# A change to a kernel

A Trainium2 kernel in raw Bass. Each change is traced through the code before it is run; then its result is given, and at the end why.

## The inputs

From the reference program:

~~~python
kernel_name = 'mk_flamingo_gated_d2_seqx_r8_9332f6'
~~~

The reference program's inputs, by name, type and shape:

~~~text
x: float32 [16, 128, 128]
ctx_512: float32 [16, 77, 64]
g_xattn: float32 [2]
g_ffn: float32 [2]
L0_xattn_Wq: float32 [128, 128]
L0_xattn_Wkv: float32 [256, 64]
L0_xattn_Wo: float32 [128, 128]
L0_ffn_gate_w: float32 [128, 8]
L0_ffn_w1: float32 [8, 128, 512]
L0_ffn_w2: float32 [8, 512, 128]
L1_xattn_Wq: float32 [128, 128]
L1_xattn_bq: float32 [128]
L1_xattn_Wk: float32 [64, 128]
L1_xattn_bk: float32 [128]
L1_xattn_Wv: float32 [64, 128]
L1_xattn_bv: float32 [128]
L1_xattn_Wo: float32 [128, 128]
L1_xattn_bo: float32 [128]
L1_ffn_Wr: float32 [8, 128]
L1_ffn_br: float32 [8]
L1_ffn_W1: float32 [8, 512, 128]
L1_ffn_b1: float32 [8, 512]
L1_ffn_W2: float32 [8, 128, 512]
L1_ffn_b2: float32 [8, 128]
L1_ffn_gamma: float32 [128]
L1_ffn_beta: float32 [128]
~~~

## The kernel

This version passes the check below. Parts that the changes do not touch are left out, as marked.

~~~python
from contextlib import ExitStack
import concourse.bass as bass
from concourse import mybir
F32 = mybir.dt.float32
I32 = mybir.dt.int32
U32 = mybir.dt.uint32
BF16 = mybir.dt.bfloat16
ALU = mybir.AluOpType
ACT = mybir.ActivationFunctionType
AX = mybir.AxisListType
P = 128
B = 16
D = 128
# ... lines 14 to 17 left out
HD = D // H
# ... lines 19 to 22 left out
SCALE = HD ** -0.5
# ... lines 24 to 26 left out
ROW = D + 1 + 8
NT = 39
UN = 4
G = 4
NC = 3
KC = 27
KS = 25
SL = 32
M = G * SL
# ... lines 36 to 41 left out
class Step:
    def __init__(self, c, i=None):
        self.c, self.i = c, i
    def back(self, n):
        return Step(self.c - n, self.i)
    def at(self, mult, add=0):
        v = self.c * mult + add
        return v if self.i is None else self.i * (UN * mult) + v
    def lap(self, n, mult, add=0):
        v = (self.c // n) * mult + add
        return v if self.i is None else self.i * (UN // n * mult) + v
    def slot(self, n):
        return self.c % n
class Stage:
    def __init__(self, sem, n, every=1, base=0):
        self.sem, self.n, self.every, self.base = sem, n, every, base
    def wait(self, eng, b, k=None):
        v = b.lap(self.every, self.n, self.base + (self.n if k is None else k))
        if not isinstance(v, int) or v > self.base:
            eng.wait_ge(self.sem, v)
class Ring:
# ... lines 63 to 67 left out
    def wait(self, eng, b):
        r = b.slot(UN)
        v = b.lap(UN, self.per, self.per + self.done[r])
        if not isinstance(v, int) or v > self.done[r]:
            eng.wait_ge(self.sems[r], v)
def pipeline(eng, n, lead, deep, step):
    for s in range(n + deep):
        step(Step(s))
def build(nc, a, out):
    ctx = ExitStack()
    with ctx:
        def sb(name, shape, dt=F32):
            return ctx.enter_context(nc.sbuf_tensor(name, shape, dt))
        def sem(name):
            return ctx.enter_context(nc.semaphore(name))
        x = sb("x", [P, B * D])
        xfa = sb("xfa", [P, B, ROW])
# ... lines 85 to 106 left out
        xn = [sb(f"xn{r}", [P, D]) for r in range(2)]
        xnT = sb("xnT", [P, T])
        stats = [sb(f"stats{r}", [P, 6]) for r in range(2)]
        mv = sb("mv", [P, UN, 2])
        rstd = sb("rstd", [P, 4, 2])
        mx = [sb(f"mx{r}", [P, H]) for r in range(2)]
# ... lines 113 to 119 stand in the diff
        oh = sb("oh", [P, 4, E])
        mb = sb("mb", [P, 2, E], BF16)
        cum = sb("cum", [P, E], BF16)
        gap = sb("gap", [P, B])
        gexp = sb("gexp", [P, B])
        gden = sb("gden", [P, B])
        w01 = sb("w01", [P, B * 2])
        w01g = sb("w01g", [P, B * 2])
        rk = sb("rk", [P, 2, E])
# ... lines 129 to 155 left out
        ob = [sb(f"ob{r}", [P, 2, D]) for r in range(UN)]
# ... lines 157 to 163 left out
        ident = sb("ident", [P, P])
# ... lines 165 to 167 left out
        less = sb("less", [P, G, SL], BF16)
        keep = sb("keep", [M, NC, G * HD])
        keep_v = sb("keep_v", [M, NC, G, G * HD])
        of_head = sb("of_head", [P, 7 * G])
        rows = sb("rows", [P, G, G])
        mask = sb("mask", [P, G])
        wide = sb("wide", [P, 512], BF16)
# ... lines 175 to 186 left out
        zero_row = sb("zero_row", [P, ROW])
        g_in = sb("g_in", [P, 4])
        tg = sb("tg", [P, 4])
# ... lines 190 to 211 left out
        bank = [banks[:, 512 * i:512 * (i + 1)] for i in range(8)]
        xg_dram = nc.dram_tensor("xg_rows", [E * REGION, ROW], F32, kind="Internal").ap()
        o_dram = [nc.dram_tensor(f"o_rows{l}", [NPAIR + NT * P, D], F32, kind="Internal").ap() for l in range(2)]
        ld = {k: sem("ld_" + k) for k in
              ("x0", "x1", "x2", "x3", "ctx", "w0", "g0", "w1", "wa1", "wa2", "wb1", "wb2", "bias")}
# ... lines 217 to 223 stand in the diff
        def tell(eng, name):
            eng.sem_inc(told[name], 1)
        def hear(eng, name):
            eng.wait_ge(told[name], 1)
        def say(ins, name):
# ... lines 229 to 231 left out
            def link(ins):
                counts[name] += 1
                ins.then_inc(own[name], 1)
                eng.wait_ge(own[name], counts[name])
            return link
# ... lines 237 to 243 stand in the diff
            {k: Stage(both[k], n, 1, l * n * (NT if k in per_tile else 0 if k == "cmb" else B)) for k, n in ONE.items()}
            | {k: Stage(both[k], n, 2, l * n * (B // 2 - (k == "cu"))) for k, n in PAIR.items()}
            for l in range(2)]
        l_row = [sem(f"l_row{g}") for g in range(len(L_LOADS))]
        l_sum, l_mv, l_rs = sem("l_sum"), sem("l_mv"), sem("l_rs")
        l_nq, l_add = sem("l_nq"), sem("l_add")
        l_nrm, l_gam, l_res = sem("l_nrm"), sem("l_gam"), sem("l_res")
        l_store, l_bet = sem("l_store"), sem("l_bet")
        def rings(name, per, n):
            sems = [sem(f"{name}{r}") for r in range(UN)]
            return [Ring(sems, per, l * n) for l in range(2)]
        s_xg = rings("s_xg", 16, NT)
        s_os = rings("s_os", 16, NT)
        s_ob = rings("s_ob", 32, B)[0]
# ... lines 258 to 263 left out
        def seq(b):
            return slice(b.c * D, (b.c + 1) * D)
        def live(b):
            return 0 <= b.c < B
        def steps(step, more=lambda s: None):
            for s in range(B + 2):
                step(Step(s))
# ... lines 271 to 280 left out
        def live_pair(b):
            return b.c % 2 == 1 and live(b)
        def chosen(s):
            if s.c >= B:
                return THIRD if s.c == B else None
            return s.back(6) if live_pair(s.back(6)) else None
        def placed(s):
            if s.c > B:
                return THIRD
            return s.back(7) if live_pair(s.back(7)) else None
        LAST, PRIOR, THIRD, FOURTH = Step(B - 1), Step(B - 3), Step(B - 5), Step(B - 7)
        LOGITS, COUNT = 2 * T, 2 * T + 2 * E
# ... lines 293 to 312 left out
        def _(sp):
# ... lines 314 to 336 left out
            def attention():
                S = layers[1]
                for c in range(B):
                    s = Step(c)
                    S["cmb"].wait(sp, s.back(UN))
                    for k in range(2):
                        sp.dma_start(ob[s.slot(UN)][:, k, :], o_dram[0][k * NTOK + c * T:k * NTOK + (c + 1) * T, :])\
                            .then_inc(s_ob[s.slot(UN)], 16)
            def load_tiles(l):
# ... lines 346 to 351 left out
                def tile(t):
# ... lines 353 to 358 left out
                    sp.dma_start(xg[t.slot(UN)][:, :], xg_dram[bass.ds(r, P), :]).then_inc(s_xg[l][t.slot(UN)], 16)
# ... lines 360 to 362 left out
            for e in range(E):
                sp.dma_start(xg_dram[e * REGION:e * REGION + P, :], zero_row[:, :]).then_inc(s_zero, 16)
# ... lines 365 to 369 left out
            layers[1]["ex"].wait(sp, Step(B - 1))
# ... lines 371 to 388 left out
        def _(pool):
            link = linker(pool, "pool")
            def fill(out_, pattern, base, mult, keep=ALU.not_equal, value=1.0):
                link(pool.affine_select(out=out_, in_=out_, compare_op=keep, fill=value, base=base,
                                        pattern=pattern, channel_multiplier=mult))
            def iota(out_, pattern, base, mult):
                pool.iota(out_, pattern=pattern, base=base, channel_multiplier=mult,
                          allow_small_or_imprecise_dtypes=True).then_inc(own["pool"], 1)
                counts["pool"] += 1
            link(pool.memset(wide[:, :], 1.0))
            tell(pool, "wide")
            link(pool.memset(ident[:, :], 0.0))
            fill(ident[:, :], [[-1, P]], 0, 1)
            tell(pool, "ident")
            link(pool.memset(rows[:, :, :], 1.0))
            fill(rows[:, :, :], [[-HD, G], [-32, G]], 0, 1, ALU.is_ge, 0.0)
            fill(rows[:, :, :], [[HD, G], [32, G]], HD - 1, -1, ALU.is_ge, 0.0)
            link(pool.memset(zero_row[:, :], 0.0))
            tell(pool, "rows")
            link(pool.memset(keep[:, :, :], 1.0))
            for lo, hi, first in ((0, 1, 0), (1, NC, KC - KS)):
                part_ = keep[:, lo:hi, :].rearrange("p c (j d) -> p c j d", j=G)
                fill(part_, [[0, hi - lo], [-SL, G], [0, HD]], -first, 1, ALU.is_ge, 0.0)
                fill(part_, [[0, hi - lo], [SL, G], [0, HD]], KC - 1, -1, ALU.is_ge, 0.0)
            link(pool.tensor_copy(keep_v[:, :, :, :], keep[:, :, :].unsqueeze(2).to_broadcast([M, NC, G, G * HD])))
            link(pool.memset(kz[:, :, :, :].rearrange("p b c (j k) -> p (b c j) k", j=G)[:, :, KC:SL], 0.0))
            tell(pool, "keep")
            link(pool.memset(mhalf[:, :], -0.5))
            link(pool.tensor_copy(identb[:, :], ident[:, :]))
            pair = ident[:, :].rearrange("p (g a j) -> p g a j", g=G, a=8)
# ... lines 419 to 421 left out
            link(pool.tensor_tensor(four, pair[:, :, 0, :], pair[:, :, 1, :], ALU.add))
            link(pool.tensor_tensor(two, four[:, 0:2, :], four[:, 2:4, :], ALU.add))
            link(pool.tensor_tensor(one, two[:, 0, :], two[:, 1, :], ALU.add))
            link(pool.memset(less[:, :, :], 0.0))
            link(pool.tensor_scalar(less[:, :, 0:KC], one.unsqueeze(2).to_broadcast([P, G, KC]), -1.0, None, ALU.mult))
            for r in range(2):
                link(pool.memset(mxp[r][:, :], 0.0))
            tell(pool, "less")
            def constants():
# ... lines 431 to 447 left out
                link(pool.tensor_copy(xfa[:, :, D], tok[:, :]))
                tell(pool, "consts")
            def rsqrt(stage_, b, out_, tmp, var, exp_):
                apart(pool)
                pool.tensor_scalar(tmp, var, EPS, None, ALU.add).then_inc(stage_.sem, 1)
                stage_.wait(pool, b, 1)
                pool.tensor_tensor(out_, tmp, exp_, ALU.pow).then_inc(stage_.sem, 1)
            def attention(l):
                S = layers[l]
                def scatter(b, j, ks=(0, 1)):
                    at = b.c - 1 + j
                    for k in ks:
                        pool.indirect_dma_start(
# ... lines 461 to 466 stand in the diff
                    pool.tensor_tensor(cum[:, :], cum[:, :], mb[:, 0, :], ALU.add).then_inc(cu.sem, 1)
                    cu.wait(pool, b, 1)
                    pool.tensor_tensor(cum[:, :], cum[:, :], mb[:, 1, :], ALU.add).then_inc(cu.sem, 1)
                def placed_rows(b):
                    S["f4"].wait(pool, b)
                    S["f2"].wait(pool, b)
# ... lines 473 to 492 stand in the diff
                        two = mv[:, s.slot(UN):s.slot(UN) + 2, :]
                        S["ln1"].wait(pool, of)
                        S["xn"].wait(pool, s.back(1))
                        rsqrt(rs, of, r_, eps_, two[:, :, 1], mhalf[:, 0:2])
                        rs.wait(pool, of, 2)
                        pool.tensor_tensor(q_, two[:, :, 0], r_, ALU.mult).then_inc(rs.sem, 1)
                        rs.wait(pool, of, 3)
                        pool.tensor_scalar(nq, q_, -1.0, None, ALU.mult).then_inc(rs.sem, 1)
                    if placed(s):
                        counted(placed(s))
                    for b, js in ((b8, (0,)), (b9, (1,))):
                        if live_pair(b) and s.c < B:
# ... lines 505 to 522 left out
            def scatter_tiles(l):
                S = layers[l]
                def tile(t):
# ... lines 526 to 528 left out
                    pool.indirect_dma_start(
                        out=o_dram[l], in_=o_sb[t.slot(UN)][:, :], in_offset=None,
                        out_offset=bass.IndirectOffsetOnAxis(ap=ids[t.slot(UN)][:, :], axis=0),
                    ).then_inc(s_os[l][t.slot(UN)], 16)
                pipeline(pool, NT, UN, 0, tile)
                for r in range(UN):
                    pool.wait_ge(s_os[l][r], s_os[l].done[r] + 16 * len(range(r, NT, UN)))
            def more(s):
# ... lines 537 to 542 stand in the diff
                scatter_tiles(l)
            def finish(b):
                pool.wait_ge(l_nrm, b + 1)
                pool.tensor_tensor(nrm[:, b, :], nrm[:, b, :], gam[:, :], ALU.mult).then_inc(l_gam, 1)
                if b not in L_ADDS:
                    pool.wait_ge(l_gam, b + 1)
                    pool.tensor_tensor(res[:, b, :], nrm[:, b, :], x[:, b * D:(b + 1) * D], ALU.add).then_inc(l_res, 1)
            pool.wait_ge(l_bet, 1)
            for n, (lo, hi) in enumerate(L_GROUPS):
                eps_, r_ = (lrs[:, k, lo:hi] for k in range(2))
                pool.wait_ge(l_mv, hi)
                pool.tensor_scalar(eps_, lmv[:, lo:hi, 1], EPS, None, ALU.add).then_inc(l_rs, 1)
# ... lines 555 to 561 left out
        def _(pe):
# ... lines 563 to 565 left out
            def tr(out_, in_, n, idn=ident):
                return pe.transpose(out_, in_, idn[0:n, 0:n])
            def unread(o, n):
                for _ in range(n):
                    mm(o, wide[:, 0:P], wide[:, 0:o.shape[1]])
# ... lines 571 to 573 left out
            def vals(l, b, o):
                cols = wv[l][:, :].rearrange("p (g j d) -> p g j d", g=G, j=G)
                for c in range(NC):
                    rows32 = ctxT[:, b * KL + c * KS:b * KL + c * KS + SL]
                    for j in range(G):
                        ins = mm(o[SL * j:SL * (j + 1), c * G * HD:(c + 1) * G * HD], rows32, cols[:, :, j, :])
# ... lines 580 to 582 left out
            def both_hear(*names):
                for n in names:
                    hear(pe, n)
            def set_up():
                hear(pe, "wide")
                unread(bank[1][:, :], 10)
                hear(pe, "ident")
# ... lines 590 to 592 left out
                say(tr(bank[0][0:C, 2 * P:3 * P], wkv_nat[:, 1, :], P), "wT")
# ... lines 594 to 599 left out
                hear(pe, "w")
                hear(pe, "ctxS0")
                keys(0, 0, bank[5], "a")
                keys(0, 0, bank[0], "d")
                for g in (1, 2):
                    hear(pe, f"ctxS{g}")
                    keys(0, g, bank[5 + g])
                say(tr(bank[3][:, 0:P], w_nat[:, 1, :], P), "woT")
# ... lines 608 to 625 left out
            def attention(l):
# ... lines 627 to 648 left out
                def scores(b):
                    S["mx"].wait(pe, b)
                    S["qe"].wait(pe, Step(min(b.c + 1, B - 1)))
# ... lines 652 to 662 left out
                def less_max(b):
                    S["mtc"].wait(pe, b)
                    for g in (2, 3, 0, 1):
                        rows32 = slice(32 * g, 32 * g + 32)
                        mm(score_bank(g)[0:M, 0:NC * T], less[rows32, :, :],
# ... lines 668 to 675 left out
                def values(b, o):
                    for c in range(NC):
                        for g in range(G):
                            ins = mm(o[32 * g:32 * g + 32, 0:T], v_s[:, b.c, c, 32 * g:32 * g + 32],
                                     probs[b.slot(2)][g][:, c * T:(c + 1) * T], c == 0, c == NC - 1)
                    ins.then_inc(S["pv"].sem, 1)
                def more_values(s):
                    if late_batch(s.c) is not None:
                        if late_batch(s.c) == VE:
                            hear(pe, "kzd0_2")
                        pe.wait_ge(v_kept, late_batch(s.c))
                        if chosen(s):
                            S["f3"].wait(pe, chosen(s), 1)
                        if placed(s):
                            S["f4"].wait(pe, placed(s), 1)
                        vals(0, late_batch(s.c), bank[7][:, 288:])
                def weights(b):
                    for c in range(NC):
                        for g in range(G):
                            ins = mm(bank[6][32 * g:32 * g + 32, T:2 * T], keep[:, c, :],
                                     probs[b.slot(2)][g][:, c * T:(c + 1) * T], c == 0, c == NC - 1)
                    ins.then_inc(S["pv"].sem, 1)
                def logits(b, o):
                    if b.c == 1:
                        pe.wait_ge(ld["g0"], 16 * 3)
                    S["c2"].wait(pe, b)
                    S["f3"].wait(pe, b.back(2), 1)
                    for j in range(2):
                        ins = mm(o[:, LOGITS + E * j:LOGITS + E * (j + 1)], xfT[:, j * P:(j + 1) * P], gate[l][:, :])
                    ins.then_inc(S["lg"].sem, 1)
# ... lines 706 to 711 left out
                def turn_rows(b, o):
                    S["f2"].wait(pe, b)
                    for j in range(2):
                        ins = tr(o[:, j * P:(j + 1) * P], xfa[:, b.c - 1 + j, 0:D], P)
                    ins.then_inc(S["t2"].sem, 1)
                def ranks(b, s):
                    S["f3"].wait(pe, b, 7)
                    S["cu"].wait(pe, b.back(2))
                    S["f4"].wait(pe, b.back(2), 1)
                    if live_pair(s.back(5)):
                        S["c2"].wait(pe, s.back(5))
                    if l == 0 and b.c == 1:
                        hear(pe, "consts")
# ... lines 725 to 729 left out
                    mm(r1, onesb[:, :], cum[:, :], False, True).then_inc(S["rk"].sem, 1)
                def step(s):
                    b1, b2, b3, b4, b5 = (s.back(n) for n in (1, 2, 3, 4, 5))
                    if live(b2):
                        if b2.c == 0:
                            upper_scores(b2)
                        lower_scores(b2)
# ... lines 737 to 747 stand in the diff
                        logits(THIRD, bank[7])
                    if live(b2):
                        turn_max(b2)
                        scores(b2)
                        less_max(b2)
                    if live(s):
                        S["xn"].wait(pe, s)
                        tr(bank[4][:, NC * T:NC * T + P], xn[s.slot(2)][:, :], P).then_inc(S["t1"].sem, 1)
                    if live(b3):
                        project(b3)
                    if live_pair(b5) and s.c < B:
                        if placed(s):
                            S["f4"].wait(pe, placed(s), 1)
# ... lines 761 to 765 left out
                    if live_pair(b4):
                        if l == 0:
                            pe.wait_ge(v_kept, min(s.c + 1, B))
                        if chosen(s):
                            S["f3"].wait(pe, chosen(s), 1)
                        if placed(s):
                            S["f4"].wait(pe, placed(s), 1)
                        turn_rows(b4, bank[7])
                    if live(b1) and b1.c > 0:
                        upper_scores(b1)
                def tail():
                    weighted(LAST)
                    weights(LAST)
# ... lines 779 to 781 left out
                    if l == 0:
                        pe.wait_ge(ld["w1"], 16 * len(LATE))
                        tr(bank[1][:, 0:E], wr_nat[:, :], E)
                        say(tr(bank[1][:, E:E + FC * E], b1_in[:, :], FC * E), "gate1")
# ... lines 786 to 792 left out
                    ranks(PRIOR, Step(B - 1))
# ... lines 794 to 801 left out
                    ranks(LAST, Step(B - 1))
# ... lines 803 to 805 left out
                    if l == 0:
                        S["f4"].wait(pe, LAST, 1)
# ... lines 808 to 815 left out
            def experts(l):
# ... lines 817 to 823 left out
                def step(s):
                    t1, t2 = s.back(1), s.back(2)
                    if tile_live(s):
                        s_xg[l].wait(pe, s)
                        S["xtc"].wait(pe, s.back(1))
                        tr(bank[0][:, 0:P], xg[s.slot(UN)][:, 0:D], P).then_inc(S["xt"].sem, 1)
# ... lines 830 to 839 left out
                    if tile_live(t2):
                        S["oc"].wait(pe, t2.back(2))
# ... lines 842 to 844 left out
                        for c in range(FC):
                            S["act"].wait(pe, t2, c + 1)
                            ins = mm(bk[:, 0:D], hidT[t2.slot(2)][:, c * P:(c + 1) * P],
# ... lines 848 to 851 left out
            for l in range(2):
# ... lines 853 to 857 left out
                hear(pe, f"tiles{l}")
                if l == 0:
                    for g in range(3):
                        hear(pe, f"kza1_{g}")
# ... lines 862 to 864 left out
                if l == 0:
                    for b in range(8):
                        vals(1, b, bank[3 + b // 4][:, b % 4 * NC * G * HD:])
                    S["oc"].wait(pe, Step(NT - 1))
                    unread(bank[0][:, :], 30)
        @block.scalar
        def _(act):
# ... lines 872 to 874 left out
            def masked(l, g, js, src, half=""):
                hear(act, f"k{l}_{g}{half}")
                r = k_rows(g)
                for j in js:
                    dst, n = k_of(r, j)
                    link(act.activation(dst, windows(src[:, :], n), ACT.Identity,
                                        scale=mask[:, j:j + 1], bias=zero_row[:, 0:1]))
                tell(act, f"kza{l}_{g}")
            def set_up():
                for g in range(3):
                    hear(act, f"ctxT{g}")
# ... lines 886 to 888 left out
                say(act.activation(tg[:, :], g_in[:, :], ACT.Tanh), "tg")
                hear(act, "rows")
                hear(act, "mask")
                masked(0, 0, (0, 1), bank[5], "a")
            def more(l):
                def first(s):
                    if s == 0:
                        hear(act, "woT")
                        say(copy(wo[0][:, :], bank[3][:, 0:P]), "woS")
# ... lines 898 to 904 left out
            def attention(l):
                S = layers[l]
                def exps(b, g, n):
                    S["st"].wait(act, b, n)
                    act.activation(probs[b.slot(2)][g][:, :], bank[(4, 5, 0, 1)[g]][0:M, 0:NC * T], ACT.Exp)\
                        .then_inc(S["ex"].sem, 1)
                def normed(s):
                    S["rs1"].wait(act, Step(s.c | 1))
                    S["t1"].wait(act, s.back(2))
                    r = s.slot(2)
                    act.activation(xn[r][:, :], x[:, seq(s)], ACT.Identity, scale=rstd[:, 1, r:r + 1],
                                   bias=rstd[:, 3, r:r + 1]).then_inc(S["xn"].sem, 1)
                def copied(b, o):
                    S["lg"].wait(act, b.back(2))
                    copy(xfT[:, :], o[:, 0:2 * P]).then_inc(S["c2"].sem, 1)
                def step(s):
                    b1, b2, b3, b4 = (s.back(n) for n in (1, 2, 3, 4))
                    if live(s) and s.c == 1:
                        normed(s)
                    if live(b1):
                        S["q"].wait(act, b1)
                        S["st"].wait(act, b3)
                        if l == 0:
                            ins = act.activation(q_s[b1.slot(2)][:, :], bank[5][:, NC * T:NC * T + P], ACT.Copy, scale=SCALE)
                        else:
                            ins = act.activation(q_s[b1.slot(2)][:, :], bank[5][:, NC * T:NC * T + P], ACT.Identity,
                                                 scale=SCALE, bias=bqs[:, :])
                        ins.then_inc(S["qe"].sem, 1)
                    if live(s) and s.c != 1:
                        normed(s)
                    if live(b2):
# ... lines 936 to 941 stand in the diff
                        if live(s):
                            S["t1"].wait(act, s)
                        exps(b2, 0, 3)
                        exps(b2, 1, 4)
                    if live(s):
# ... lines 947 to 949 left out
                    if live_pair(b4):
                        S["t2"].wait(act, b4)
                        copied(b4, bank[7])
                def tail():
# ... lines 954 to 958 left out
                    S["t2"].wait(act, LAST)
                    copied(LAST, bank[6])
                    if l == 0:
                        masked(1, 1, range(G), bank[4])
                        masked(1, 2, range(G), bank[0])
                        hear(act, "gate1")
                        copy(gate[1][:, :], bank[1][:, 0:E])
                        say(copy(b1_cols[:, :], bank[1][:, E:E + FC * E]), "gate1S")
# ... lines 967 to 969 left out
                    hear(act, f"gap{l}")
                    say(act.activation(gexp[:, :], gap[:, :], ACT.Exp), f"gexp{l}")
                    if l == 0:
                        act.activation(preload[:, 0:1], zero_row[:, 0:1], ACT.Gelu_apprx_tanh)
                return step, tail
            def experts(l):
# ... lines 976 to 978 left out
                def step(s):
                    if tile_live(s):
                        S["xt"].wait(act, s)
                        S["m1"].wait(act, s.back(2))
                        copy(xgT[s.slot(2)][:, :], bank[0][:, 0:P]).then_inc(S["xtc"].sem, 1)
                    t = s.back(1)
                    if tile_live(t):
                        S["m1"].wait(act, t)
                        S["m2"].wait(act, t.back(2))
                        bk, hid = bank[1 + t.slot(2)], hidT[t.slot(2)]
                        if l == 0:
                            act.activation(hid[:, :], bk[:, :], func).then_inc(S["act"].sem, FC)
                        else:
                            act.reg_load(c_reg[t.slot(UN)], r_col[0:1, bass.ds(t.at(1), 1)])
                            e4 = act.snap(c_reg[t.slot(UN)], min_val=0, max_val=(E - 1) * FC)
                            for c in range(FC):
                                act.activation(hid[:, c * P:(c + 1) * P], bk[:, c * P:(c + 1) * P], func,
                                               bias=b1_cols[:, bass.ds(e4 + c, 1)]).then_inc(S["act"].sem, 1)
                return step
            set_up()
            for l in range(2):
                if l == 1:
                    hear(act, "late")
                step, tail = attention(l)
                steps(step, more(l))
                tail()
                if l == 1:
                    hear(act, "cols")
                    hear(act, "gate1S")
                pipeline(act, NT, 8, 1, experts(l))
                if l == 0:
                    act.activation(preload[:, 1:2], zero_row[:, 0:1], ACT.Exp)
            for n, (lo, hi) in enumerate(L_GROUPS):
                act.wait_ge(l_nq, n + 1)
                for b in range(lo, hi):
                    act.activation(nrm[:, b, :], mix[:, b, :], ACT.Identity, scale=lrs[:, 1, b:b + 1],
                                   bias=lrs[:, 3, b:b + 1]).then_inc(l_nrm, 1)
        @block.vector
        def _(_dve):
# ... lines 1018 to 1023 left out
            def masked(g, js, src, half=""):
                hear(dve, f"k0_{g}{half}")
                r = k_rows(g)
                for j in js:
                    dst, n = k_of(r, j)
                    link(dve.tensor_scalar(dst, windows(src[:, :], n), mask[:, j:j + 1], None, ALU.mult))
                tell(dve, f"kzd0_{g}")
            def values_kept(b, src):
                dve.tensor_tensor(v_s[:, b, :, :].rearrange("p c (g j d) -> p (c g) j d", g=G, j=G),
                                  src[:, 0:NC * G * HD].rearrange("p (q d) -> p q d", d=HD).unsqueeze(2)
                                  .to_broadcast([M, NC * G, G, HD]),
                                  keep_v[:, :, :, :].rearrange("p c g (j d) -> p (c g) j d", j=G), ALU.mult)\
                    .then_inc(v_kept, 1)
            def set_up():
# ... lines 1038 to 1041 left out
                tell(dve, "ones")
                hear(dve, "wT")
# ... lines 1044 to 1046 left out
                tell(dve, "w")
                hear(dve, "rows")
                link(dve.tensor_reduce(mask[:, :], rows[:, :, :], AX.X, ALU.max))
                tell(dve, "mask")
            def more(l):
                def first(s):
                    if s == 0:
                        masked(0, (2, 3), bank[0], "d")
                        hear(dve, "keep")
# ... lines 1056 to 1066 left out
            def late():
                link(dve.tensor_copy(bo_3[0:1, :], bo_in[0:1, :]))
                for p in (slice(32, 33), slice(64, 65)):
                    link(dve.tensor_copy(bo_hi[p, 0, :], bo_in[p, :]))
                    link(dve.tensor_tensor(bo_res[p, :], bo_in[p, :], bo_hi[p, 0, :], ALU.subtract))
                    if p.start == 32:
                        link(dve.tensor_copy(bo_3[p, :], bo_res[p, :]))
                    else:
                        link(dve.tensor_copy(bo_hi[p, 1, :], bo_res[p, :]))
                        link(dve.tensor_tensor(bo_3[p, :], bo_res[p, :], bo_hi[p, 1, :], ALU.subtract))
                link(dve.tensor_scalar(bqs[:, :], bq[:, :], SCALE, None, ALU.mult))
                link(dve.tensor_scalar(gam[:, :], gam[:, :], tg[:, 3:4], None, ALU.mult))
                link(dve.tensor_scalar(bet[:, :], bet[:, :], tg[:, 3:4], None, ALU.mult))
                tell(dve, "late")
            def norm_stats(stage_, b, src, st_, mv_, k0):
                apart(dve)
                dve.bn_stats(st_, src).then_inc(stage_.sem, 1)
                stage_.wait(dve, b, k0 + 1)
                apart(dve)
                dve.bn_aggr(mv_, st_).then_inc(stage_.sem, 1)
            def attention(l):
                S = layers[l]
# ... lines 1089 to 1101 stand in the diff
                    S["rs1"].wait(dve, Step((n.c | 1) - UN))
                    norm_stats(S["ln1"], n, x[:, seq(n)], stats[n.slot(2)][:, :], mv[:, n.slot(UN), :], 0)
                def maxima(b):
                    r = b.slot(2)
                    S["mp"].wait(dve, b.back(2))
                    for n, g in enumerate((2, 0)):
# ... lines 1108 to 1116 left out
                    if l == 0 and b.c == 0:
                        hear(dve, "less")
                    dve.tensor_copy(hi, m).then_inc(S["mp"].sem, 1)
                    S["mp"].wait(dve, b, 1)
                    dve.tensor_tensor(by_group(mxp[r], G), m, hi, ALU.subtract).then_inc(S["mp"].sem, 1)
                def read_logits(b, o):
                    f3, raw = S["f3"], o[:, LOGITS:LOGITS + 2 * E].rearrange("p (j e) -> p j e", j=2)
                    S["lg"].wait(dve, b)
                    if l == 0:
                        dve.tensor_copy(lg[:, :, :], raw).then_inc(f3.sem, 1)
                    else:
                        dve.tensor_tensor(lg[:, :, :], raw, bc3(br[:, :], 2), ALU.add).then_inc(f3.sem, 1)
                def choose(b):
                    f3, first = S["f3"], b.c - 1
                    taken_ = xfa[:, first:first + 2, D + 1:D + 3].bitcast(U32)
                    if l == 0 and b.c == 1:
                        hear(dve, "consts")
                    f3.wait(dve, b, 1)
                    for j in range(2):
                        dve.max(top[:, first + j, :], lg[:, j, :]).then_inc(f3.sem, 1)
                    f3.wait(dve, b, 3)
                    for j in range(2):
                        dve.max_index(xfa[:, first + j, D + 1:D + 9].bitcast(U32), top[:, first + j, :], lg[:, j, :])\
                            .then_inc(f3.sem, 1)
                    f3.wait(dve, b, 5)
                    S["f4"].wait(dve, b.back(2))
                    ohv = oh[:, :, :].rearrange("p (j k) e -> p j k e", k=2)
                    dve.tensor_tensor(ohv, iota8[:, :].unsqueeze(1).unsqueeze(1).to_broadcast([P, 2, 2, E]),
                                      taken_.unsqueeze(3).to_broadcast([P, 2, 2, E]), ALU.is_equal).then_inc(f3.sem, 1)
                    f3.wait(dve, b, 6)
                    S["cu"].wait(dve, b.back(2))
                    dve.tensor_tensor(mb[:, :, :], ohv[:, :, 0, :], ohv[:, :, 1, :], ALU.add).then_inc(f3.sem, 1)
                def read_ranks(b):
                    S["rk"].wait(dve, b)
                    dve.tensor_tensor(rk[:, :, :], bank[7][:, 272:288].rearrange("p (j e) -> p j e", j=2),
                                      bc3(regoff[:, :], 2), ALU.add).then_inc(S["f4"].sem, 1)
                def place(b):
                    f4, c = S["f4"], b.c
                    f4.wait(dve, b, 1)
                    dve.tensor_tensor(pick[:, :, :].rearrange("p (j k) e -> p k j e", k=2),
                                      oh[:, :, :].rearrange("p (j k) e -> p k j e", k=2),
                                      rk[:, :, :].unsqueeze(1).to_broadcast([P, 2, 2, E]), ALU.mult)\
                        .then_inc(f4.sem, 1)
                    f4.wait(dve, b, 2)
                    with nc.allow_low_precision(reason="row numbers, exact in float32 and int32"):
                        dve.tensor_reduce(slots[:, c - 1:c + 1, :].rearrange("p j k -> p (j k)"), pick[:, :, :],
                                          AX.X, ALU.add).then_inc(f4.sem, 1)
                def divided(b, o):
# ... lines 1165 to 1170 left out
                    dve.tensor_tensor(ons[:, :], o[:, 0:T], den[:, :], ALU.mult).then_inc(rc.sem, 1)
                def residual(b):
                    S["wo"].wait(dve, b)
                    dve.scalar_tensor_tensor(x[:, seq(b)], bank[6][:, 2 * T:3 * T], tg[:, l:l + 1], x[:, seq(b)],
                                             ALU.mult, ALU.add).then_inc(S["x2"].sem, 1)
                def row_stats(b):
                    f1 = S["f1"]
                    S["x2"].wait(dve, b)
                    S["f2"].wait(dve, b.back(2))
                    for j in range(2):
                        dve.bn_stats(fstats[:, j, :], x[:, seq(b.back(1 - j))]).then_inc(f1.sem, 1)
                    for j in range(2):
                        f1.wait(dve, b, j + 1)
                        dve.bn_aggr(fmv[:, j, :], fstats[:, j, :]).then_inc(f1.sem, 1)
                def step(s):
                    b2, b3 = s.back(2), s.back(3)
                    if s.c == 0:
                        stats_of(s)
                        stats_of(Step(1))
                    if live(b2):
                        maxima(b2)
                    if live(b3):
                        S["pv"].wait(dve, b3)
                        divided(b3, bank[6])
                    if placed(s):
                        if chosen(s):
                            S["lg"].wait(dve, chosen(s))
# ... lines 1198 to 1203 left out
                    if l == 0 and late_batch(s.c - 1) is not None:
                        dve.wait_ge(v_made, late_batch(s.c - 1) + 1)
                        if live_pair(s.back(5)):
                            S["c2"].wait(dve, s.back(5))
                        values_kept(late_batch(s.c - 1), bank[7][:, 288:])
                    if live(Step(s.c + 2)):
                        stats_of(Step(s.c + 2))
                    if live(b3):
                        if l == 0 and b3.c == 0:
                            hear(dve, "tg")
                        residual(b3)
                    if live_pair(b3):
                        row_stats(b3)
# ... lines 1217 to 1223 stand in the diff
                def tail():
                    divided(LAST, bank[5])
                    S["lg"].wait(dve, PRIOR)
                    read_logits(PRIOR, bank[7])
                    residual(LAST)
# ... lines 1229 to 1238 left out
            def route(l):
                tt, ts = dve.tensor_tensor, dve.tensor_scalar
                def total(out_, in_):
                    link(dve.tensor_reduce(out_, in_, AX.X, ALU.add))
                hear(dve, f"count{l}")
# ... lines 1244 to 1246 left out
                link(tt(cmp8[:, :, :], bc3(tE[:, :], E), lt8[:, :, :], ALU.mult))
                total(cE[:, :], cmp8[:, :, :])
                link(dve.scalar_tensor_tensor(dA[:, :], tE[:, :], float(-P), region7[:, :], ALU.mult, ALU.add))
                link(tt(dB[:, :], region7[:, :], nE[:, :], ALU.subtract))
                link(tt(dB[:, 0:E - 1], dB[:, 0:E - 1], nE[:, 1:E], ALU.add))
                link(tt(t8a[:, :, :], inner(iotat[:, :], E), bc3(cE[:, :], NT), ALU.is_ge))
                link(tt(t8b[:, :, :], t8a[:, :, :], bc3(dA[:, :], NT), ALU.mult))
                total(t_up[:, :], t8b[:, :, :])
                link(tt(t8b[:, :, :], t8a[:, :, :], bc3(dB[:, :], NT), ALU.mult))
                total(t_end[:, :], t8b[:, :, :])
                link(tt(t_up[:, :], t_up[:, :], first_row[:, :], ALU.add))
                link(dve.scalar_tensor_tensor(t_row[:, :], t_end[:, :], nE[:, 0:1], t_up[:, :], ALU.add, ALU.min))
                link(dve.tensor_copy(r_row[:, :], t_row[:, :]))
                tell(dve, f"rowsT{l}")
                total(t_e[:, :], t8a[:, :, :])
                link(ts(t_ec[:, :], t_e[:, :], float(E - 1), None, ALU.min))
                link(ts(r_exp[:, :], t_ec[:, :], float(F), None, ALU.mult))
                link(dve.scalar_tensor_tensor(t_valid[:, :], t_row[:, :], iotap[:, :], t_up[:, :], ALU.add, ALU.is_ge))
                link(tt(t_alt[:, :], t_valid[:, :], altbase[:, :], ALU.mult))
                link(tt(t_alt[:, :], altbase[:, :], t_alt[:, :], ALU.subtract))
                tell(dve, f"tiles{l}")
                if l == 1:
                    link(ts(r_col[:, :], t_ec[:, :], float(FC), None, ALU.mult))
                    tell(dve, "cols")
            def gate_gaps(l):
                link(dve.tensor_tensor(gap[:, :], top[:, :, 1], top[:, :, 0], ALU.subtract))
                tell(dve, f"gap{l}")
            def gate_weights(l):
                tt, ts = dve.tensor_tensor, dve.tensor_scalar
                hear(dve, f"gexp{l}")
                wv_ = w01[:, :].rearrange("p (b k) -> p b k", k=2)
                link(ts(gden[:, :], gexp[:, :], 1.0, None, ALU.add))
                link(dve.reciprocal(wv_[:, :, 0], gden[:, :]))
                link(tt(wv_[:, :, 1], wv_[:, :, 0], gexp[:, :], ALU.mult))
            def experts(l):
                S = layers[l]
                w_reg = [dve.alloc_register(f"w_expert{l}_{k}") for k in range(UN)]
                def step(s):
                    if tile_live(s):
                        dve.reg_load(w_reg[s.slot(UN)], r_exp[0:1, bass.ds(s.at(1), 1)])
                        e = dve.snap(w_reg[s.slot(UN)], min_val=0, max_val=(E - 1) * F)
                        S["m1"].wait(dve, s.back(2))
                        apart(dve)
                        dve.tensor_copy(w1s[s.slot(2)][:, :], wa1[:, bass.ds(e, F)]).then_inc(S["wc"].sem, 1)
                    t = s.back(1)
                    if tile_live(t):
                        r, idt = t.slot(UN), S["id"]
# ... lines 1294 to 1297 left out
                        dve.tensor_scalar(idf[:, 0:1], xg[r][:, D + 1:D + 2].bitcast(U32), t_e[:, one], float(NTOK),
                                          ALU.not_equal, ALU.mult).then_inc(idt.sem, 1)
                        idt.wait(dve, t, 1)
                        dve.tensor_tensor(idf[:, 1:2], idf[:, 0:1], xg[r][:, D:D + 1], ALU.add).then_inc(idt.sem, 1)
                        idt.wait(dve, t, 2)
                        dve.tensor_scalar(ids[r][:, :], idf[:, 1:2], t_valid[:, one], t_alt[:, one],
                                          ALU.mult, ALU.add).then_inc(idt.sem, 1)
                    t = s.back(2)
                    if tile_live(t):
# ... lines 1307 to 1309 left out
                        o, src = o_sb[t.slot(UN)][:, :], bank[5 + t.slot(2)][:, 0:D]
                        if l == 0:
                            ins = dve.tensor_copy(o, src)
                        else:
                            e = dve.snap(w_reg[t.slot(UN)], min_val=0, max_val=(E - 1) * F)
                            ins = dve.tensor_tensor(o, src, b2_rows[:, bass.ds(e, D)], ALU.add)
                        ins.then_inc(S["oc"].sem, 1)
                    if l == 0 and 2 <= s.c < 6:
                        kept_from((s.c + 10,), bank[7][:, (s.c - 2) * NC * G * HD:], B + 4 + s.c - 2)
                    if s.c == 6:
                        gate_weights(l)
                    if l == 0 and s.c == 8:
                        dve.wait_ge(ld["w1"], 16 * len(LATE))
# ... lines 1323 to 1328 stand in the diff
                link(dve.memset(cum[:, :], 0.0))
                step, tail = attention(l)
                steps(step, more(l))
                tail()
                S = layers[l]
                S["f4"].wait(dve, LAST)
# ... lines 1335 to 1340 left out
                else:
                    dve.wait_ge(ld["bias"], 16)
# ... lines 1343 to 1347 left out
                else:
                    xv = x[:, :].rearrange("p (b d) -> p b d", b=B)
                    link(dve.tensor_tensor(xv, xv, bet[:, :].unsqueeze(1).to_broadcast([P, B, D]), ALU.add))
                    dve.sem_inc(l_bet, 1)
            def shift(n):
                lo, hi = L_GROUPS[n]
                dve.wait_ge(l_rs, 2 * n + 2)
                dve.scalar_tensor_tensor(lrs[:, 3, lo:hi], lmv[:, lo:hi, 0], -1.0, lrs[:, 1, lo:hi],
                                         ALU.mult, ALU.mult).then_inc(l_nq, 1)
            def add(b):
                dve.wait_ge(l_gam, b + 1)
                dve.tensor_tensor(res[:, b, :], nrm[:, b, :], x[:, b * D:(b + 1) * D], ALU.add).then_inc(l_add, 1)
            for b in range(B + 1):
                if b < B:
                    dve.wait_ge(l_row[[b < hi for lo, hi in L_LOADS].index(True)], 32)
                    dve.scalar_tensor_tensor(mix[:, b, :], obx[:, 0, b, :], w01[:, 2 * b:2 * b + 1],
                                             xfa[:, b, 0:D], ALU.mult, ALU.add).then_inc(l_sum, 1)
# ... lines 1365 to 1367 left out
                if b < B:
                    dve.wait_ge(l_sum, 3 * b + 1)
                    dve.scalar_tensor_tensor(mix[:, b, :], obx[:, 1, b, :], w01[:, 2 * b + 1:2 * b + 2],
                                             mix[:, b, :], ALU.mult, ALU.add).then_inc(l_sum, 1)
# ... lines 1372 to 1376 left out
                for c in L_ADDS:
                    hi = [h for l_, h in L_GROUPS if c < h][0]
                    if b == min(hi + 5 + c % 2, B):
                        add(c)
# ... lines 1381 to 1399 left out
~~~

## The check

Each version is built for the chip and then run in the instruction-level simulator with its race detector on. The run must end, and the outputs must be finite and agree with the reference within bounds. A version can fail by a data race, a semaphore race, a deadlock, NaN or inf, wrong values, a read of memory that it has not written, or a refusal by the build. The simulator fills memory that was never written with NaN and refuses most reads of bytes that still belong to an earlier tile.

## Change 1, to the kernel above

~~~diff
--- before.py
+++ after.py
@@ -113,7 +113,7 @@
         mxp = [sb(f"mxp{r}", [P, P], BF16) for r in range(2)]
         fstats = sb("fstats", [P, 2, 6])
         fmv = sb("fmv", [P, 2, 2])
-        frs = sb("frs", [P, 2, 2])
+        frs = sb("frs", [P, 2, 3])
         xfT = sb("xfT", [P, 2 * T])
         lg = sb("lg", [P, 2, E])
         top = sb("top", [P, B, 8])
@@ -217,7 +217,7 @@
         const = sem("const")
         own = {e: sem("own_" + e) for e in ("pool", "dve", "act", "pe")}
         told = {k: sem("m_" + k) for k in
-                ("wide", "ident", "rows", "keep", "less", "consts", "tg", "wT", "w", "mask", "ones", "woT", "woS", "late", "gate1", "gate1S", "cols",
+                ("wide", "ident", "rows", "keep", "less", "consts", "tg", "wT", "w", "mask", "ones", "woT", "woS", "late", "w01g", "gate1", "gate1S", "cols",
                  "k0_0a", "k0_0d") + tuple(f"{k}{g}" for k in ("ctxT", "ctxS") for g in range(3)) + tuple(
                     f"{k}{l}_{g}" for l in range(2) for k, n in (("k", 3), ("kzd", 3), ("kza", 3))
                     for g in range(n)) + tuple(f"{k}{l}" for l in range(2) for k in ("count", "rowsT", "tiles", "gap", "gexp"))}
@@ -237,7 +237,7 @@
         ONE = dict(cmb=2, ln1=2, xn=1, t1=1, c1=1, q=1, qe=1, sc=4, mx=2, mp=2, mt=1, mtc=1, st=4, ex=4,
                    pv=2, rc=2, wo=1, x2=1,
                    xt=1, xtc=1, id=3, wc=1, m1=1, act=FC, m2=1, oc=1)
-        PAIR = dict(rs1=4, f1=4, rs2=2, f2=2, t2=1, c2=1, lg=1, f3=7, rk=1, f4=3, cu=2)
+        PAIR = dict(rs1=4, f1=4, rs2=3, f2=2, t2=1, c2=1, lg=1, f3=7, rk=1, f4=3, cu=2)
         both = {k: sem(f"s_{k}") for k in ONE | PAIR}
         per_tile = ("xt", "xtc", "id", "wc", "m1", "act", "m2", "oc")
         layers = [
@@ -461,6 +461,10 @@
                             out=xg_dram, in_=xfa[:, at, :], in_offset=None,
                             out_offset=bass.IndirectOffsetOnAxis(ap=slots[:, at, k:k + 1], axis=0),
                         ).then_inc(s_sc[b.c // 2 % 2], 16)
+                def first_row_added(n):
+                    s_ob.wait(pool, n)
+                    pool.scalar_tensor_tensor(x[:, seq(n)], ob[n.slot(UN)][:, 0, :], w01g[:, 2 * n.c:2 * n.c + 1],
+                                              x[:, seq(n)], ALU.mult, ALU.add).then_inc(S["cmb"].sem, 1)
                 def counted(b):
                     cu = S["cu"]
                     S["rk"].wait(pool, b)
@@ -473,20 +477,22 @@
                 def deviations(b):
                     S["f1"].wait(pool, b)
                     rsqrt(S["rs2"], b, frs[:, :, 1], frs[:, :, 0], fmv[:, :, 1], mhalf[:, 0:2])
+                    S["rs2"].wait(pool, b, 2)
+                    pool.scalar_tensor_tensor(frs[:, :, 2], fmv[:, :, 0], -1.0, frs[:, :, 1], ALU.mult, ALU.mult)\
+                        .then_inc(S["rs2"].sem, 1)
                 def step(s):
                     b4, b8, b9 = (s.back(n) for n in (4, 8, 9))
                     if live_pair(b4):
                         deviations(b4)
-                    if live_pair(b4) and b4.c < B - 3:
-                        S["rs2"].wait(pool, b4)
-                        for j in range(2):
-                            pool.tensor_scalar(xfa[:, b4.c - 1 + j, 0:D], x[:, seq(b4.back(1 - j))], fmv[:, j, 0:1],
-                                               frs[:, j, 1:2], ALU.subtract, ALU.mult).then_inc(S["f2"].sem, 1)
                     if s.c == B:
                         placed_rows(FOURTH.back(2))
                         scatter(FOURTH.back(2), 1)
                     if s.c == B + 1:
                         scatter(FOURTH, 1)
+                    if l == 1:
+                        for n in ((0, 1, 2) if s.c == 0 else (s.c + 2,)):
+                            if live(Step(n)):
+                                first_row_added(Step(n))
                     if live(s) and s.c % 2 == 0:
                         rs, of = S["rs1"], Step(s.c + 1)
                         eps_, r_, q_, nq = (rstd[:, k, :] for k in range(4))
@@ -537,6 +543,8 @@
                 if s == 0:
                     constants()
             for l in range(2):
+                if l == 1:
+                    hear(pool, "w01g")
                 step, tail = attention(l)
                 steps(step, more if l == 0 else lambda s: None)
                 tail()
@@ -737,11 +745,11 @@
                     if live(b3):
                         weighted(b3)
                         values(b3, bank[6])
+                    if live(b3):
+                        weights(b3)
                     if live(b1):
                         S["c1"].wait(pe, b1)
                         mm(bank[5][:, NC * T:NC * T + P], wq[l][:, :], xnT[:, :]).then_inc(S["q"].sem, 1)
-                    if live(b3):
-                        weights(b3)
                     if placed(s):
                         ranks(placed(s), s)
                     if s.c == B:
@@ -936,6 +944,11 @@
                         S["mt"].wait(act, b2)
                         S["st"].wait(act, b3)
                         copy(mxs[:, :], bank[3][:, W:W + T // 2].bitcast(BF16)).then_inc(S["mtc"].sem, 1)
+                        if live_pair(b4) and b4.c < B - 3:
+                            S["rs2"].wait(act, b4)
+                            for j in range(2):
+                                act.activation(xfa[:, b4.c - 1 + j, 0:D], x[:, seq(b4.back(1 - j))], ACT.Identity,
+                                               scale=frs[:, j, 1:2], bias=frs[:, j, 2:3]).then_inc(S["f2"].sem, 1)
                         S["pv"].wait(act, b2.back(2))
                         exps(b2, 2, 1)
                         exps(b2, 3, 2)
@@ -1089,13 +1102,9 @@
                 def stats_of(n):
                     if l == 1:
                         cm = S["cmb"]
-                        s_ob.wait(dve, n)
-                        for k in range(2):
-                            if k:
-                                cm.wait(dve, n, 1)
-                            dve.scalar_tensor_tensor(x[:, seq(n)], ob[n.slot(UN)][:, k, :],
-                                                     w01g[:, 2 * n.c + k:2 * n.c + k + 1], x[:, seq(n)],
-                                                     ALU.mult, ALU.add).then_inc(cm.sem, 1)
+                        cm.wait(dve, n, 1)
+                        dve.scalar_tensor_tensor(x[:, seq(n)], ob[n.slot(UN)][:, 1, :], w01g[:, 2 * n.c + 1:2 * n.c + 2],
+                                                 x[:, seq(n)], ALU.mult, ALU.add).then_inc(cm.sem, 1)
                         cm.wait(dve, n, 2)
                     elif n.c % 4 == 0:
                         dve.wait_ge(ld[f"x{n.c // 4}"], 16)
@@ -1217,7 +1226,7 @@
                     if chosen(s):
                         choose(chosen(s))
                 def normalised(b):
-                    S["rs2"].wait(dve, b)
+                    S["rs2"].wait(dve, b, 2)
                     for j in range(2):
                         dve.tensor_scalar(xfa[:, b.c - 1 + j, 0:D], x[:, seq(b.back(1 - j))], fmv[:, j, 0:1],
                                           frs[:, j, 1:2], ALU.subtract, ALU.mult).then_inc(S["f2"].sem, 1)
@@ -1323,6 +1332,7 @@
                         late()
                     if l == 0 and s.c == 10:
                         link(dve.tensor_scalar(w01g[:, :], w01[:, :], tg[:, 2:3], None, ALU.mult))
+                        tell(dve, "w01g")
                 return step
             set_up()
             for l in range(2):
~~~

### Trace

1. The diff, hunk by hunk.
- `frs` grows from [P,2,2] to [P,2,3], 8 bytes per partition.
- `told` gains `"w01g"`.
- `rs2` goes from 2 to 3 increments per pair.
- New Pool function `first_row_added(n)`: waits on `s_ob`, updates `x[:, seq(n)]` from `ob[..][:, 0, :]` and `w01g`, adds 1 to `cmb`.
- `deviations` adds a wait at 2 and a third op into `frs[:, :, 2]`. Pool's normalising loop into `xfa` (with its `f2` increments) goes. In layer 1 Pool calls `first_row_added` for 0, 1, 2 at step 0, then for `s.c + 2`.
- Pool hears `"w01g"` before layer 1.
- PE: `weights(b3)` moves ahead of the `c1` wait and the query matmul (bank 6 against bank 5).
- ACT gains the normalising loop, after `mtc` and before the `pv` wait.
- DVE `stats_of` loses `s_ob.wait` and the k=0 op, and keeps `cm.wait(dve, n, 1)`, the k=1 op and `cm.wait(dve, n, 2)`.
- DVE `normalised` waits for `rs2` at 2.
- DVE tells `"w01g"` after writing it.

2. `frs` and `rs2`. `PAIR` rs2=3: two increments from `rsqrt`, one from the new op. For b=1 in layer 0, `lap(2, 3, k)` gives k, so `S["rs2"].wait(pool, b, 2)` is 2, pow is done and the third op reads a finished `frs[:, :, 1]`. The layer 1 base is 3·(16/2)=24, and eight pairs give 24. The counts agree.

3. Can Pool overwrite `frs` for pair 3 while ACT still reads pair 1? `deviations(3)` waits for `f1(3)`. DVE's `row_stats(3)` first runs `S["f2"].wait(dve, b.back(2))`, so both ACT ops of pair 1 have finished. That also protects `fmv`. For pairs 13 and 15 the DVE reads only `frs[:, j, 1:2]`, which exists at count 2; the third op writes another column and reads the same `fmv`. No overlap there.

4. ACT normalising. `live_pair(b4) and b4.c < B - 3` takes 1, 3, ..., 11 at steps 5 to 15. The enclosing `live(b2)` holds for steps 2 to 17, so none is dropped. Func(scale·x+bias) with bias = -mean·r is (x-mean)·r. `frs[:, j, 2:3]` is a [P,1] fp32 operand. The `f2` count per pair is still 2, and its writer changes from ACT to DVE between pairs 11 and 13. DVE passed the `f2(11)` wait in `row_stats(13)`, so those increments do not mix.

5. Does that ACT wait close a cycle? At step 5 ACT needs `rs2(1)`. Pool needs `f1(1)`, made by DVE at step 4 after `x2(1)`, which needs `wo(1)` from PE's step 4. None of these depends on ACT's step 5 exps. Pool's removed writes to `xfa` leave the scatter's need for them: `placed_rows` still has `S["f2"].wait(pool, b)`. The rest of the scatter path is in left-out lines.

6. PE reorder. `weights(b3)` has no wait of its own. It follows `values(b3, bank[6])`, and reads the same `probs`, so that input was already needed by the earlier call. It writes bank 6 columns T:2T, and the moved-past matmul writes bank 5. Both `pv` increments remain, giving 2 per batch. `weighted(b3)`, partly unseen, still precedes both.

7. `w01g` on Pool. Writer: `link(dve.tensor_scalar(w01g...))`, whose link waits for completion, then `tell`. Pool hears it before layer 1. The told semaphore has one increment and one listener. DVE reaches step 10 of `experts(0)` without needing Pool's layer 1, so the hear cannot block for ever.

8. Is `pool.scalar_tensor_tensor` legal? All operands are in SBUF (`x`, `ob`, `w01g`, `fmv`, `frs`), which meets the rule that GpSimd cannot touch PSUM. The Trainium skill does not say whether Pool takes this opcode. The printed old code uses two Pool ops for -mean·r in `rs1`, which raises doubt but decides nothing.

9. `cmb` has two incrementing engines now. `ONE` gives cmb=2 and base 0 in both layers, and layer 0 does not increment it in the printed lines. The wait values are 2n+1 for k=1 and 2n+2 for k=2. Can Pool run ahead? At layer 1, step 0, it executes `for n in ((0, 1, 2) ...)`; each call waits only on `s_ob.wait(pool, n)`. SP loads batches 0 to 3 with no positive `cmb` wait: `s.back(UN)` is negative, so the value is at most 0. Pool can raise `cmb` to 3 with no DVE increment at all.

10. First DVE trip, n=0. `cm.wait(dve, 0, 1)` is ≥1, and Pool's op 0 has finished. DVE issues the k=1 op, whose completion adds 1. `cm.wait(dve, 0, 2)` is ≥2, intended as Pool 0 plus DVE 0. It can equally be met by Pool 0 plus Pool 1. `norm_stats` then reads `x[:, seq(0)]` by `bn_stats`, while DVE's write may be in flight. `apart(dve)` is unseen, but the wait itself has two possible sets of increments, and no line orders Pool 1 after DVE 0.

11. Is the k=1 wait also broken? For n, DVE has issued only n increments before it, so 2n+1 needs at least n+1 from Pool. Pool's op n is done: the data is safe. Pool's and DVE's increments of the shared count remain unordered.

12. SP's use of the count. For c=4, `S["cmb"].wait(sp, Step(0))` is ≥2, again met by Pool 0 and Pool 1. The DMA then writes `ob[0]` in both k halves, while DVE may not have read `ob[0][:, 1, :]` for batch 0. Middle trip, c=8: the value is 10, reachable with 6 from Pool and 4 from DVE, leaving DVE's batch 4 unread. Pool's lead has no gate strong enough: its `s_ob.wait` for n=4 depends on this same weak wait. So real bytes are at risk too.

13. Last trips: Pool does n=15 at s.c=13 and DVE does `stats_of(15)` at s.c=13. The totals come to 32, so nothing hangs; the fault is in which increments meet each value.

14. Weighing. Layer 0 closes throughout on the printed lines. In layer 1 the first `cm.wait(dve, n, 2)` can be met by Pool's next increment instead of DVE's own, with nothing ordering the two engines' increments. Data races on `x` and `ob` follow from the same cause but come behind the ambiguous wait. A build refusal of the Pool op stays possible but has no supporting line. The forecast is a semaphore race on `cmb`.

Verdict before the run: it fails with a semaphore race (chance of passing: 5 in 100).

### Result

The version was refused by the build.

~~~text
ValueError: I-1226: Engine Pool is invalid for TensorScalarPtr instruction. Must be DVE. A scalar_tensor_tensor runs only on the Vector engine (DVE), and the compiler refuses the program. Use nc.vector.scalar_tensor_tensor
  line 549, in _: steps(step, more if l == 0 else lambda s: None)
  line 270, in steps: step(Step(s))
  line 486, in step: deviations(b4)
  line 481, in deviations: pool.scalar_tensor_tensor(frs[:, :, 2], fmv[:, :, 0], -1.0, frs[:, :, 1], ALU.mult, ALU.mult)\
~~~

## Trying a fix

The build refuses `pool.scalar_tensor_tensor`: that instruction runs only on DVE. The message stops at line 481, the new third op of `deviations`; the same slip stands in `first_row_added`. Both need `tensor_tensor` and `tensor_scalar`, which Pool already uses, so `rs2` becomes 4 and each first row takes two Pool increments. Behind the refusal stands the `cmb` race of steps 9 to 12: 2 is met by Pool's batches 0 and 1. Pool therefore gets its own count, `cm0`, and `cmb` stays with DVE, whose increment SP may trust for both halves of `ob`. Also, `normalised` waits only for `rs2` 2, so a later `bn_aggr` could overwrite `fmv` while Pool still reads the mean, likely in the tail; it has to wait for all four.

~~~diff
--- before.py
+++ after.py
@@ -235,12 +235,12 @@
                 eng.wait_ge(own[name], counts[name])
             return link
-        ONE = dict(cmb=2, ln1=2, xn=1, t1=1, c1=1, q=1, qe=1, sc=4, mx=2, mp=2, mt=1, mtc=1, st=4, ex=4,
+        ONE = dict(cmb=1, cm0=2, ln1=2, xn=1, t1=1, c1=1, q=1, qe=1, sc=4, mx=2, mp=2, mt=1, mtc=1, st=4, ex=4,
                    pv=2, rc=2, wo=1, x2=1,
                    xt=1, xtc=1, id=3, wc=1, m1=1, act=FC, m2=1, oc=1)
-        PAIR = dict(rs1=4, f1=4, rs2=3, f2=2, t2=1, c2=1, lg=1, f3=7, rk=1, f4=3, cu=2)
+        PAIR = dict(rs1=4, f1=4, rs2=4, f2=2, t2=1, c2=1, lg=1, f3=7, rk=1, f4=3, cu=2)
         both = {k: sem(f"s_{k}") for k in ONE | PAIR}
         per_tile = ("xt", "xtc", "id", "wc", "m1", "act", "m2", "oc")
         layers = [
-            {k: Stage(both[k], n, 1, l * n * (NT if k in per_tile else 0 if k == "cmb" else B)) for k, n in ONE.items()}
+            {k: Stage(both[k], n, 1, l * n * (NT if k in per_tile else 0 if k in ("cmb", "cm0") else B)) for k, n in ONE.items()}
             | {k: Stage(both[k], n, 2, l * n * (B // 2 - (k == "cu"))) for k, n in PAIR.items()}
             for l in range(2)]
@@ -464,6 +464,9 @@
                 def first_row_added(n):
                     s_ob.wait(pool, n)
-                    pool.scalar_tensor_tensor(x[:, seq(n)], ob[n.slot(UN)][:, 0, :], w01g[:, 2 * n.c:2 * n.c + 1],
-                                              x[:, seq(n)], ALU.mult, ALU.add).then_inc(S["cmb"].sem, 1)
+                    cm0, first_row_ = S["cm0"], ob[n.slot(UN)][:, 0, :]
+                    pool.tensor_scalar(first_row_, first_row_, w01g[:, 2 * n.c:2 * n.c + 1], None,
+                                       ALU.mult).then_inc(cm0.sem, 1)
+                    cm0.wait(pool, n, 1)
+                    pool.tensor_tensor(x[:, seq(n)], x[:, seq(n)], first_row_, ALU.add).then_inc(cm0.sem, 1)
                 def counted(b):
                     cu = S["cu"]
@@ -479,6 +482,7 @@
                     rsqrt(S["rs2"], b, frs[:, :, 1], frs[:, :, 0], fmv[:, :, 1], mhalf[:, 0:2])
                     S["rs2"].wait(pool, b, 2)
-                    pool.scalar_tensor_tensor(frs[:, :, 2], fmv[:, :, 0], -1.0, frs[:, :, 1], ALU.mult, ALU.mult)\
-                        .then_inc(S["rs2"].sem, 1)
+                    pool.tensor_tensor(frs[:, :, 2], fmv[:, :, 0], frs[:, :, 1], ALU.mult).then_inc(S["rs2"].sem, 1)
+                    S["rs2"].wait(pool, b, 3)
+                    pool.tensor_scalar(frs[:, :, 2], frs[:, :, 2], -1.0, None, ALU.mult).then_inc(S["rs2"].sem, 1)
                 def step(s):
                     b4, b8, b9 = (s.back(n) for n in (4, 8, 9))
@@ -1103,8 +1107,8 @@
                     if l == 1:
                         cm = S["cmb"]
-                        cm.wait(dve, n, 1)
+                        S["cm0"].wait(dve, n)
                         dve.scalar_tensor_tensor(x[:, seq(n)], ob[n.slot(UN)][:, 1, :], w01g[:, 2 * n.c + 1:2 * n.c + 2],
                                                  x[:, seq(n)], ALU.mult, ALU.add).then_inc(cm.sem, 1)
-                        cm.wait(dve, n, 2)
+                        cm.wait(dve, n)
                     elif n.c % 4 == 0:
                         dve.wait_ge(ld[f"x{n.c // 4}"], 16)
@@ -1227,5 +1231,5 @@
                         choose(chosen(s))
                 def normalised(b):
-                    S["rs2"].wait(dve, b, 2)
+                    S["rs2"].wait(dve, b)
                     for j in range(2):
                         dve.tensor_scalar(xfa[:, b.c - 1 + j, 0:D], x[:, seq(b.back(1 - j))], fmv[:, j, 0:1],
~~~

Pool now runs only op kinds that the passing kernel ran there. Each batch goes from two `cm0` increments on Pool to one `cmb` increment on DVE, and SP reloads `ob` only after that, so no count mixes engines. `rs2` closes at 32 per layer. The risks are a left-out user of `cmb` that names a count, a left-out order on `x` or `xfa` that Pool's old normalising loop had supplied, and the build accepting one more semaphore. A pass is likelier than not. Chance of passing: 76 in 100.

The patched version passed the check.

The run confirms that, with both Pool uses rewritten, the version builds and passes; it was not run on a chip. It tested no hunk alone, so neither the `cmb` race nor the `fmv` overlap is shown to have been real. The patch cures the refusal and keeps the change's split. It gives up `normalised` overlapping Pool's bias operations. The forecast's "no count mixes engines" is false: ACT and DVE both raise `f2`. "likely in the tail" guessed at left-out lines.

## Why change 1 failed

The rule that decides the case comes from the build's message: this instruction belongs to DVE alone. Where the operands lie does not matter. The kernel was safe before the change because each printed use of it stood on `dve`. The build stopped in layer 0, at Pool's step `s.c` = 5 with `b4.c` = 1; `first_row_added`, called only in layer 1, was never reached.

On a chip. The build refuses this version, so no program exists and nothing reaches a chip.

The trace in hindsight. Step 8 reached the line and asked the right question. Step 14 then dropped it as having "no supporting line". Its sentence "Layer 0 closes throughout on the printed lines" was false: the refused instruction is issued in layer 0.

The printed code gave a warning. Pool formed -mean·r in `rs1` with a `tensor_tensor` and a `tensor_scalar`, while DVE's `shift` did the same product in one `dve.scalar_tensor_tensor`. A refusal by the build also comes before any race, so an unproven opcode in layer 0 ranked ahead of a layer 1 race.

The `cmb` race of steps 9 to 12 stands in the code of the failing version, which never ran. The patched version lacks it: Pool raises `cm0`, and only DVE raises `cmb`.

Step 3 closed with "No overlap there", which the printed lines do not support. For pair 13, `normalised` waits only for `rs2` at 2, and its `f2` increments are what `row_stats(15)` waits for. No printed wait keeps that call from rewriting `fmv` while Pool's third operation still reads it. The patched version makes `normalised` wait for all four `rs2` increments.

To carry over. When a change adds an instruction to Pool that the kernel so far issued only on DVE, settle whether that engine accepts it before weighing races; for `scalar_tensor_tensor` the build's message says it must be DVE.
